# A change to a kernel

A Trainium2 kernel in raw Bass. Each change is traced through the code before it is run; then its result is given, and at the end why.

## The kernel

This version passes the check below. Parts that the changes do not touch are left out, as marked.

~~~python
from contextlib import ExitStack
import numpy as np
import concourse.bass as bass
from concourse import mybir
ALU = mybir.AluOpType
ACT = mybir.ActivationFunctionType
AX_X = mybir.AxisListType.X
F32 = mybir.dt.float32
F16 = mybir.dt.float16
BF16 = mybir.dt.bfloat16
U32 = mybir.dt.uint32
I32 = mybir.dt.int32
P = 128
BATCH, T, C = 8, 512, 128
TILES = T // P
NT = BATCH * TILES
H, D = 16, 8
WINDOW = 64
QB = WINDOW
HG = 4
ROWS = 32
E, HID = 8, 256
HC = HID // P
NS = 16
DG = P // NS
G = C // DG
QUARTER, QUARTERS = 32, C // 32
SUBS = G // QUARTERS
RANK = 64
EPS = 1e-5
DT_MIN, DT_MAX = 0.001, 0.1
UP = 1024.0
W_UP = {"w1": 16.0, "w2": 8.0, "w3": 16.0}
Y_UP = W_UP["w2"] * W_UP["w3"]
E_MAX = 0.1052
LOG_POLY = np.polynomial.chebyshev.Chebyshev.interpolate(
    lambda e: np.log1p(e) / e, 5, domain=[1e-9, E_MAX]).convert(kind=np.polynomial.Polynomial).coef
RSQRT_LINKS = 12
MOMENT_LINKS = 1 + RSQRT_LINKS
STAT_LINKS = 2 * MOMENT_LINKS
def rsqrt(dve, chained, v, y, t, first):
    chained(dve.tensor_scalar(v, v, EPS, None, ALU.add), first + 1)
    chained(dve.tensor_scalar(t.bitcast(I32), v.bitcast(I32), 1, None, ALU.logical_shift_right), first + 2)
    dve.tensor_scalar(y.bitcast(I32), t.bitcast(I32), -1.0, float(0x5F3759DF), ALU.mult, ALU.add)
    chained(dve.tensor_scalar(v, v, -0.5, None, ALU.mult), first + 3)
    for k in range(3):
        chained(dve.tensor_tensor(t, y, y, ALU.mult), first + 4 + 3 * k)
        chained(dve.tensor_tensor(t, t, v, ALU.mult), first + 5 + 3 * k)
        chained(dve.scalar_tensor_tensor(y, t, 1.5, y, ALU.add, ALU.mult), first + 6 + 3 * k)
def moments(dve, chained, st, mv, rstd, tmp, t0, end, link):
    for t in range(t0, min(end, NT)):
        ins = dve.bn_aggr(mv[:, t, :], st[:, t, :])
    chained(ins, link + 1)
    rsqrt(dve, chained, mv[:, t0:end, 1], rstd[:, t0:end, 0], tmp[:, t0:end], link + 1)
def attention(nc, sb, psum, sem, X, K, W, loaded, x_loaded, st_out):
    assert E == BATCH
    PAD = QB
    PART = NT // 4
    AHEAD = TILES
    st = sb("a_st", [P, NT, 6], F32)
    mv = sb("a_mv", [P, NT + AHEAD, 2], F32)
# ... lines 62 to 66 left out
    rot_cos = sb("a_rot_cos", [P, 2 * C], F32)
    rot_sin = sb("a_rot_sin", [P, 2 * C], F32)
    rot = sb("a_rot", [P, 2 * C], F32)
    qs = sb("a_qs", [P, TILES, H * ROWS], F16)
    ks = sb("a_ks", [P, TILES, H * ROWS], F16)
# ... lines 72 to 79 left out
    yT = sb("a_yT", [P, C], F32)
    psS = [psum(f"a_psS{r}", [P, 512], F32) for r in range(HG)]
    psA = psum("a_psA", [P, 512], F32)
    psD = psum("a_psD", [P, 2 * HG, P], F16)
    psT = psum("a_psT", [P, 512], F32)
    psY = psum("a_psY", [P, 512], F32)
    made = sem("a_made")
    stats_ready = sem("a_stats_ready")
    start = sem("a_start")
    xn_ready = sem("a_xn_ready")
    xT_up = sem("a_xT_up")
    xT_ready = sem("a_xT_ready")
    qkv_up = sem("a_qkv_up")
    v_ready = sem("a_v_ready")
    rope_ready = sem("a_rope_ready")
    rot_ready = sem("a_rot_ready")
    hi_ready = sem("a_hi_ready")
# ... lines 97 to 116 left out
    w_low = sem("a_w_low")
    dve_step = sem("a_dve_step")
    HEADS = 24
    def per_head(stack, slot):
        return stack[:, slot, :].rearrange("p (h r) -> p h r", r=ROWS)
    with nc.Block() as block:
        @block.gpsimd
        def _(pool):
            pool.memset(xnT[:, 0:PAD], 0.0).then_inc(start, 1)
            pool.memset(qkT[:, :, 0:PAD], 0.0).then_inc(start, 1)
            pool.memset(v_sb[:], 0.0).then_inc(start, 1)
            pool.memset(qs[:], 0.0).then_inc(start, 1)
            pool.memset(ks[:], 0.0).then_inc(start, 1)
            pool.wait_ge(start, 5)
            pool.memset(v_sb[:, :, :, D:D + 1], 1.0).then_inc(start, 1)
            pool.memset(ks[:].rearrange("p s (h r) -> p (s h) r", r=ROWS)[:, :, HEADS:HEADS + 1], 1.0).then_inc(start, 1)
            def stack(n, i):
                pool.wait_ge(rope_ready, (n + 1) * 3)
                pool.wait_ge(hi_ready, n * 2)
                pool.wait_ge(lo_ready, n * 2)
                pool.tensor_tensor(rot[:], rot_cos[:], rot_sin[:], ALU.add).then_inc(rot_ready, 1)
                pool.wait_ge(hi_ready, (n + 1) * 2)
                pool.wait_ge(rot_ready, n + 1)
                for half, out, lo in ((0, per_head(qs, i), 8), (1, per_head(ks, i), 16)):
                    pool.tensor_tensor(out[:, :, lo:lo + 8], rot[:, half * C:(half + 1) * C].rearrange("p (h d) -> p h d", d=D),
                                       out[:, :, 0:8], ALU.subtract).then_inc(lo_ready, 1)
            def low_weights(e, k, n):
                pool.wait_ge(w_high, e * 3 + (k + 1))
                w, h, lo = (x[:, e].rearrange("p a c -> p (a c)") if n == "w3" else x[:, e, :]
                            for x in (W[n], W[n + "h"], W[n + "l"]))
                pool.tensor_tensor(lo, w, h, ALU.subtract).then_inc(w_low, 1)
            for n in range(3):
                stack(n, n)
            with pool.Fori(0, BATCH) as b:
                for i in range(TILES):
                    stack(b * TILES + (i + 3), (i + 3) % TILES)
                    if i > 0:
                        low_weights(b, i - 1, ("w1", "w2", "w3")[i - 1])
            pool.wait_ge(w_low, 3 * E)
        @block.scalar
        def _(act):
            act.wait_ge(start, 7)
            def turned(n, ni):
                act.wait_ge(xT_up, n + 1)
                act.copy(xnT[:, PAD + ni * P:PAD + (ni + 1) * P], psT[:, 0:P]).then_inc(xT_ready, 1)
            def step(t, i, ends=True, takes=True, scores=True):
                c, n, ni, a, ai = t + 1, t + 2, (i + 2) % TILES, t + 3, (i + 3) % TILES
                def exponentials(r):
                    if takes:
                        act.wait_ge(pv_up, c)
                        act.wait_ge(s2_up, c * HG + (r + 1))
                        act.activation(prob[:, r, :], psS[r][:], ACT.Exp, scale=float(D) ** -0.5).then_inc(p_ready, 1)
                if scores:
                    act.wait_ge(st_up, n + 1)
                    act.copy(qkT[:, :, PAD + ni * P:PAD + (ni + 1) * P], psD[:]).then_inc(qkT_ready, 1)
                if ends:
                    act.wait_ge(pv_up, t + 1)
                    act.copy(yc[:], psY[:]).then_inc(yc_ready, 1)
                if takes:
                    act.wait_ge(q2_up, c + 1)
                    act.copy(q2T[:], psD[:, 0:HG, :]).then_inc(q2_ready, 1)
                exponentials(0)
                if ends:
                    act.wait_ge(yT_up, t + 1)
                    act.copy(yT[:], psT[:, 0:P]).then_inc(yT_ready, 1)
                exponentials(1)
                act.wait_ge(rope_ready, (a + 1) * 3)
                act.copy(v_sb[:, 2 * ai:2 * ai + 2, :, 0:D],
                         psA[:, 256:512].rearrange("p (w h d) -> p w h d", w=2, d=D)).then_inc(v_ready, 1)
                exponentials(2)
                exponentials(3)
                act.wait_ge(rot_ready, a + 1)
                for half, out in ((0, per_head(qs, ai)), (1, per_head(ks, ai)[:, :, 0:16])):
                    act.copy(out.rearrange("p h (a d) -> p h a d", a=2)[:, :, :, 0:D],
                             rot[:, half * C:(half + 1) * C].rearrange("p (h d) -> p h d", d=D).unsqueeze(2)
                             .broadcast_to([P, H, 2, D])).then_inc(hi_ready, 1)
                turned(a + 1, (ai + 1) % TILES)
            def high_weights(e, n):
                w, h = (x[:, e].rearrange("p a c -> p (a c)") if n == "w3" else x[:, e, :] for x in (W[n], W[n + "h"]))
                act.mul(h, w, W_UP[n])
                act.mul(w, w, W_UP[n]).then_inc(w_high, 1)
            turned(0, 0)
            step(-3, 1, False, False, False)
            step(-2, 2, False, False)
            step(-1, 3, False)
            act.wait_ge(loaded["w"][0], loaded["w"][1])
            with act.Fori(0, BATCH) as b:
                for i in range(TILES):
                    step(b * TILES + i, i)
                    if i < 3:
                        high_weights(b, ("w1", "w2", "w3")[i])
        @block.vector
        def _(dve):
            def chained(ins, value):
                ins.then_inc(dve_step, 1)
                dve.wait_ge(dve_step, value)
            def stats(t0, end):
                dve.wait_ge(x_loaded, 16 * (-(-end // PART)))
                for t in range(t0, end):
                    dve.bn_stats(st[:, t, :], X[:, t, :]).then_inc(stats_ready, 1)
                dve.wait_ge(stats_ready, end)
            dve.wait_ge(*loaded["a"])
            dve.tensor_copy(K["ident_bf"][:], K["ident"][:]).then_inc(made, 1)
            dve.tensor_copy(K["masks_bf"][:], K["masks"][:]).then_inc(made, 1)
            dve.memset(mv[:, NT:, :], 1.0)
            stats(0, PART)
            dve.memset(pad[:], 0.0)
            moments(dve, chained, st, mv, rstd, tmp, 0, PART, 0)
            def norm(n):
                dve.wait_ge(xT_up, n)
                dve.tensor_scalar(xn[:], X[:, n, :], mv[:, n, 0:1], rstd[:, n, :], ALU.subtract, ALU.mult).then_inc(xn_ready, 1)
            def step(t, i, ends=True, takes=True, scores=True):
                c, n, ni, a, ai = t + 1, t + 2, (i + 2) % TILES, t + 3, (i + 3) % TILES
                if ends:
                    y = psY[:].rearrange("p (r g d) -> p g r d", r=HG, d=ROWS)
                    dve.wait_ge(y_up, t + 1)
                    dve.reciprocal(rden[:].rearrange("p (g r) -> p g r", r=HG), y[:, :, :, D]).then_inc(rden_ready, 1)
                    dve.wait_ge(rden_ready, t + 1)
                    dve.wait_ge(yT_up, t)
                    dve.tensor_tensor(yn[:].rearrange("p (g r d) -> p g r d", r=HG, d=D), y[:, :, :, 0:D],
                                      rden[:].rearrange("p (g r) -> p g r", r=HG).unsqueeze(3)
                                      .broadcast_to([P, HG, HG, D]), ALU.mult).then_inc(yn_ready, 1)
                qk = psA[:, 0:256].rearrange("p (h a d) -> p h a d", a=2, d=4)
                crossed = rot_sin[:].rearrange("p (h a d) -> p h a d", a=2, d=4)
                cos = K["cos"][:, ai, :].unsqueeze(1).broadcast_to([P, 4 * H, 4])
                sin = K["sin"][:, ai, :].unsqueeze(1).broadcast_to([P, 2 * H, 4])
                nsin = K["nsin"][:, ai, :].unsqueeze(1).broadcast_to([P, 2 * H, 4])
                dve.wait_ge(qkv_up, a + 1)
                dve.wait_ge(rot_ready, a)
                dve.tensor_tensor(rot_cos[:].rearrange("p (h d) -> p h d", d=4),
                                  psA[:, 0:256].rearrange("p (h d) -> p h d", d=4), cos, ALU.mult).then_inc(rope_ready, 1)
                dve.tensor_tensor(crossed[:, :, 0, :], qk[:, :, 1, :], sin, ALU.mult).then_inc(rope_ready, 1)
                dve.tensor_tensor(crossed[:, :, 1, :], qk[:, :, 0, :], nsin, ALU.mult).then_inc(rope_ready, 1)
                norm(a + 1)
                if ends:
                    dve.wait_ge(out_up, t + 1)
                    dve.tensor_tensor(X[:, t, :], X[:, t, :], psT[:, 0:C], ALU.add).then_inc(x_done, 1)
                if scores:
                    for r in range(HG):
                        dve.wait_ge(s1_up, n * HG + (r + 1))
                        dve.tensor_reduce(mx[:].rearrange("p (g r) -> p g r", r=HG)[:, :, r],
                                          psS[r][:].rearrange("p (g k) -> p g k", g=HG), AX_X, ALU.max).then_inc(s1_used, 1)
                    dve.wait_ge(s1_used, (n + 1) * HG)
                    dve.tensor_scalar(per_head(qs, ni)[:, :, HEADS], mx[:], -1.0, None, ALU.mult).then_inc(m_ready, 1)
                if ends:
                    dve.wait_ge(x_done, t + 1)
                    dve.bn_stats(st_out[:, t, :], X[:, t, :])
            norm(0)
            step(-3, 1, False, False, False)
            stats(PART, NT)
            dve.memset(pad[:], 0.0)
            step(-2, 2, False, False)
            moments(dve, chained, st, mv, rstd, tmp, PART, NT + AHEAD, MOMENT_LINKS)
            step(-1, 3, False)
            with dve.Fori(0, BATCH) as b:
                for i in range(TILES):
                    step(b * TILES + i, i)
        @block.tensor
        def _(pe):
            pe.wait_ge(start, 7)
            pe.wait_ge(made, 2)
            def masked(bank, mask):
                pe.matmul(bank[:], K["ident_bf"][:], mask.unsqueeze(1).broadcast_to([P, HG, P]), start=True, stop=True)
            def turn(n, t=None):
                pe.wait_ge(xn_ready, n + 1)
                if t is not None:
                    pe.wait_ge(x_done, t + 1)
                else:
                    pe.wait_ge(xT_ready, n)
                pe.transpose(psT[:, 0:P], xn[:], K["ident"][:]).then_inc(xT_up, 1)
            def step(t, i, ends=True, takes=True, scores=True):
                c, ci, n, ni, a, ai = t + 1, (i + 1) % TILES, t + 2, (i + 2) % TILES, t + 3, (i + 3) % TILES
# ... lines 289 to 314 left out
                def probabilities(r):
                    pe.wait_ge(q2_ready, c + 1)
                    pe.wait_ge(s1_used, c * HG + (r + 1))
                    masked(psS[r], K["mask_k"][:, 0 if ci == 0 else 1, :])
                    for g in range(HG):
                        for j in range(2):
                            w = 2 * ci + j
                            last = pe.matmul(psS[r][:, g * P + QB * j:g * P + QB * (j + 1)],
                                             qkT[ROWS * r:ROWS * r + HEADS + 1, HG + g, QB * w:QB * w + P],
                                             q2T[ROWS * r:ROWS * r + HEADS + 1, g, QB * j:QB * (j + 1)],
                                             start=False, stop=True, skip_group_check=True)
                    last.then_inc(s2_up, 1)
                def values(r):
                    pe.wait_ge(v_ready, c + 1)
                    pe.wait_ge(yn_ready, c)
                    pe.wait_ge(p_ready, c * HG + (r + 1))
                    for j in range(2):
                        for g in range(HG):
                            last = pe.matmul(psY[ROWS * g:ROWS * (g + 1), r * P + QB * j:r * P + QB * (j + 1)],
                                             v_sb[:, 2 * ci + j, HG * g + r, :],
                                             prob[:, r, g * P + QB * j:g * P + QB * (j + 1)], start=True, stop=True)
                    if r == HG - 1:
                        last.then_inc(pv_up, 1)
# ... lines 338 to 350 left out
                if takes:
                    probabilities(0)
                    if ends:
                        pe.wait_ge(yn_ready, t + 1)
                        pe.transpose(psT[:, 0:P], yn[:], K["ident"][:]).then_inc(yT_up, 1)
                    probabilities(1)
                for r in range(HG):
# ... lines 358 to 366 left out
                    if takes and r < HG - 2:
                        probabilities(r + 2)
                if not takes:
                    turn(a + 1)
            turn(0)
            step(-3, 1, False, False, False)
            step(-2, 2, False, False)
            step(-1, 3, False)
            with pe.Fori(0, BATCH) as b:
                for i in range(TILES):
                    step(b * TILES + i, i)
def mixture(nc, sb, psum, sem, X, K, W, tag, st, st_out=None, x_out=None):
    pad = sb(tag + "pad", [P, 1], F32)
# ... lines 380 to 414 left out
    h_ready = sem(tag + "h_ready")
# ... lines 416 to 421 left out
    FRONT = 9
    UNITS = E * HC
    NORM, TURN, LOGITS, GATES = 1, 2, 3, 6
    with nc.Block() as block:
        @block.vector
        def _(dve):
            dve.sem_inc(y_used, 2)
            def chained(ins, value):
                ins.then_inc(dve_step, 1)
                dve.wait_ge(dve_step, value)
            def norms(b):
                dve.wait_ge(xT_up, b)
                for i in range(TILES):
                    t = b * TILES + i
                    ins = dve.tensor_scalar(xn[:, i, :], X[:, t, :], mv[:, t, 0:1], rstd[:, t, :],
                                            ALU.subtract, ALU.mult)
                ins.then_inc(xn_ready, 1)
# ... lines 439 to 451 left out
            def gates(b, slot):
                s0 = b * FRONT + STAT_LINKS
                dve.wait_ge(th_ready, b + 1)
                half = 0.5 / Y_UP
                chained(dve.tensor_scalar(w12[:, :, 0], th[:], half, half, ALU.mult, ALU.add), s0 + 5)
                chained(dve.tensor_scalar(w12[:, :, 1], th[:], -half, half, ALU.mult, ALU.add), s0 + 6)
                every = [P, TILES, 2, E]
                chained(dve.tensor_tensor(pick[:], K["iota"][:].unsqueeze(1).unsqueeze(1).broadcast_to(every),
                                          idf[:].unsqueeze(3).broadcast_to(every), ALU.is_equal), s0 + 7)
                chained(dve.tensor_tensor(pick[:], pick[:], w12[:].unsqueeze(3).broadcast_to(every), ALU.mult), s0 + 8)
                chained(dve.tensor_tensor(gate[:, slot, :, :], pick[:, :, 0, :], pick[:, :, 1, :], ALU.add), s0 + 9)
            def hidden(b, n):
                dve.wait_ge(su_ready, b * UNITS + (n + 1))
                dve.wait_ge(v_up, b * UNITS + (n + 1))
                if n >= 2:
                    dve.wait_ge(hl_ready, b * UNITS + (n - 1))
                dve.tensor_tensor(hf[:, n % 2, :], su[:, n % 2, :], psV[n % 2][:], ALU.mult).then_inc(h_ready, 1)
            def collect(b, e, slot):
                dve.wait_ge(y_up, b * E + (e + 1))
                dve.wait_ge(y_used, b * E + (e + 2))
                for i in range(TILES):
                    ins = dve.scalar_tensor_tensor(X[:, b * TILES + i, :], psY[e % 2][:, i * P:(i + 1) * P],
                                                   gate[:, slot, i, e:e + 1], X[:, b * TILES + i, :],
                                                   ALU.mult, ALU.add)
                ins.then_inc(y_used, 1)
# ... lines 477 to 502 left out
        def _(pool):
            def low_x(b, slot):
                pool.wait_ge(xT_ready, b * 2 + 2)
                pool.tensor_tensor(xl[:, slot, :], xnT[:], xh[:, slot, :], ALU.subtract).then_inc(xl_ready, 1)
            def low(b, n):
                pool.wait_ge(hh_ready, b * UNITS + (n + 1))
                pool.tensor_tensor(hl[:, n % 4, :], hf[:, n % 2, :], hh[:, n % 4, :], ALU.subtract).then_inc(hl_ready, 1)
            low_x(0, 0)
            for n in range(HC):
                low(0, n)
            with pool.Fori(0, BATCH // 2) as b2:
                for half in range(2):
                    for e in range(E):
                        for c in range(HC):
                            low(b2 * 2 + half, (e + 1) * HC + c)
                        if e == TURN:
                            low_x(b2 * 2 + (half + 1), (half + 1) % 2)
        @block.scalar
        def _(act):
            def turned(b, slot):
                act.wait_ge(xT_up, b + 1)
                act.wait_ge(xl_ready, b)
                act.copy(xnT[:], psT[:]).then_inc(xT_ready, 1)
                act.copy(xh[:, slot, :], psT[:]).then_inc(xT_ready, 1)
            def gap_tanh(b):
                act.wait_ge(gap_ready, b + 1)
                act.activation(th[:], gap[:], ACT.Tanh, scale=0.5).then_inc(th_ready, 1)
            def silu(b, n):
                act.wait_ge(u_up, b * UNITS + (n + 1))
                if n >= 2:
                    act.wait_ge(h_ready, b * UNITS + (n - 1))
                act.activation(su[:, n % 2, :], psU[n % 2][:], ACT.Silu, scale=1.0 / W_UP["w1"]).then_inc(su_ready, 1)
            def high(b, n):
                act.wait_ge(h_ready, b * UNITS + (n + 1))
                if n >= 4:
                    act.wait_ge(y_up, b * E + (n // HC - 1))
                elif n >= 2:
                    act.wait_ge(y_up, b * E)
                act.copy(hh[:, n % 4, :], hf[:, n % 2, :]).then_inc(hh_ready, 1)
            turned(0, 0)
            gap_tanh(0)
            for n in range(HC):
                silu(0, n)
                high(0, n)
            with act.Fori(0, BATCH // 2) as b2:
                for half in range(2):
                    b = b2 * 2 + half
                    for e in range(E):
                        for c in range(HC):
                            silu(b, (e + 1) * HC + c)
                        for c in range(HC):
                            high(b, (e + 1) * HC + c)
                        if e == TURN:
                            turned(b2 * 2 + (half + 1), (half + 1) % 2)
                        if e == LOGITS + 2:
                            gap_tanh(b2 * 2 + (half + 1))
        @block.tensor
        def _(pe):
            def turn(b):
                pe.wait_ge(xn_ready, b + 1)
                for i in range(TILES):
                    ins = pe.transpose(psT[:, i * P:(i + 1) * P], xn[:, i, :], K["ident"][:])
                ins.then_inc(xT_up, 1)
            def logits(b):
                pe.wait_ge(xT_ready, b * 2 + 1)
                for i in range(TILES):
                    ins = pe.matmul(psL[:, i * E:(i + 1) * E], xnT[:, i * P:(i + 1) * P], W["g"][:], start=True, stop=True)
                ins.then_inc(lg_up, 1)
            def thrice(out, wh, wl, slot):
                pe.matmul(out, wh, xh[:, slot, :], start=True, stop=False)
                pe.matmul(out, wh, xl[:, slot, :], start=False, stop=False)
                return pe.matmul(out, wl, xh[:, slot, :], start=False, stop=True)
            def up(b, e, slot):
                for c in range(HC):
                    n, ee, cols = e * HC + c, e % E, slice(c * P, (c + 1) * P)
                    if n >= 2:
                        pe.wait_ge(su_ready, b * UNITS + (n - 1))
                    thrice(psU[n % 2][:], W["w1h"][:, ee, cols], W["w1l"][:, ee, cols], slot).then_inc(u_up, 1)
                    if n >= 2:
                        pe.wait_ge(h_ready, b * UNITS + (n - 1))
                    thrice(psV[n % 2][:], W["w2h"][:, ee, cols], W["w2l"][:, ee, cols], slot).then_inc(v_up, 1)
            def down(b, e):
                pe.wait_ge(hl_ready, b * UNITS + (e + 1) * HC)
                pe.wait_ge(y_used, b * E + (e + 1))
                for i in range(TILES):
                    out = psY[e % 2][:, i * P:(i + 1) * P]
                    for c in range(HC):
                        s, tok = (e * HC + c) % 4, slice(i * P, (i + 1) * P)
                        pe.matmul(out, hh[:, s, tok], W["w3h"][:, e, c, :], start=(c == 0), stop=False)
                        pe.matmul(out, hh[:, s, tok], W["w3l"][:, e, c, :], start=False, stop=False)
                        ins = pe.matmul(out, hl[:, s, tok], W["w3h"][:, e, c, :], start=False, stop=(c == HC - 1))
                ins.then_inc(y_up, 1)
            turn(0)
            logits(0)
            pe.wait_ge(xl_ready, 1)
            up(0, 0, 0)
            with pe.Fori(0, BATCH // 2) as b2:
                for half in range(2):
                    b = b2 * 2 + half
                    for e in range(E):
                        if e == E - 1:
                            pe.wait_ge(xl_ready, b2 * 2 + (half + 2))
                        up(b, e + 1, half if e < E - 1 else (half + 1) % 2)
                        down(b, e)
                        if e == TURN - 1:
                            turn(b2 * 2 + (half + 1))
                        if e == LOGITS:
                            logits(b2 * 2 + (half + 1))
        if x_out is not None:
            @block.sync
            def _(sp):
                with sp.Fori(0, BATCH) as b:
                    sp.wait_ge(y_used, b * E + (E + 2))
                    sp.dma_start(x_out[:, bass.ds(b * TILES, TILES), :], X[:, bass.ds(b * TILES, TILES), :]).then_inc(stored, 16)
                sp.wait_ge(stored, 16 * BATCH)
def log_factors():
    roots = np.roots(LOG_POLY[::-1])
    real = [r.real for r in roots if abs(r.imag) < 1e-9]
    pairs = [(r.real, r.imag ** 2) for r in roots if r.imag > 1e-9]
    assert len(real) == 1 and len(pairs) == 2
    return float(LOG_POLY[-1]), float(real[0]), [(float(a), float(b)) for a, b in pairs]
def scan(nc, sb, psum, sem, X, K, W, loaded, st, st_out):
# ... lines 625 to 634 left out
    dx = sb("s_dx", [P, T], F32)
    halves = sb("s_halves", [P, 4, T], F16)
    spreads = sb("s_spreads", [P, 2, QUARTERS, T], F16)
    Brep = sb("s_Brep", [P, 2, T], F32)
    Crep = sb("s_Crep", [P, 2, T], F32)
    abar = sb("s_abar", [P, 4, T], F32)
    dbx = sb("s_dbx", [P, 2, T], F32)
    hst = sb("s_hst", [P, 4, T], F32)
    hc = sb("s_hc", [P, 8, T], F32)
    yT = sb("s_yT", [P, T], F32)
    lead, root, pairs = log_factors()
    D_diag = sb("s_D_diag", [P, P], F32)
    shift = sb("s_shift", [P, 3], F32)
    psE = [psum(f"s_psE{i}", [P, 512], F32) for i in range(2)]
    psX = [psum(f"s_psX{i}", [P, 512], F32) for i in range(4)]
# ... lines 650 to 652 left out
    made = sem("s_made")
# ... lines 654 to 659 left out
    hi_ready = sem("s_hi_ready")
# ... lines 661 to 665 left out
    dbx_ready = sem("s_dbx_ready")
    h_ready = sem("s_h_ready")
# ... lines 668 to 671 left out
    x_done = sem("s_x_done")
    dve_step = sem("s_dve_step")
    LINKS = 6
    MOVES = 16 * 4 * QUARTERS
    LAG = 6
    Y, OUT, ADD = G + LAG, G + LAG + 1, G + LAG + 1
    BODY = {"norm": 8, "turn": 12, "r": 13, "z": 14, "squares": 14, "deltas": (14, 15, 16, 17, 19), "high": 17, "B": 20, "C": 21}
    HEAD = {"norm": 0, "turn": 1, "r": 2, "z": 3, "squares": 3, "deltas": (3, 4, 5, 6, 7), "high": 6, "B": 4, "C": 5}
    FIRST = ADD + 1 - G
    assert FIRST == BODY["norm"] and FIRST > HEAD["deltas"][-1]
    def turns(eng, steps):
        steps(0, 0, 0, FIRST, 1, HEAD)
        with eng.Fori(0, BATCH // 2 - 1) as b2:
            for half in range(2):
                steps(b2 * 2 + half, half, FIRST, G + FIRST, b2 * 2 + (half + 2), BODY)
        steps(BATCH - 2, 0, FIRST, G + FIRST, None, {})
        steps(BATCH - 1, 1, FIRST, G + FIRST, None, {})
    def has(b, g):
        return not isinstance(b, int) or b * G + g < BATCH * G
    with nc.Block() as block:
        @block.vector
        def _(dve):
            dve.memset(shift[:, 0:1], -pairs[0][0])
            dve.memset(shift[:, 1:2], -pairs[1][0])
            dve.memset(shift[:, 2:3], pairs[1][1])
            dve.wait_ge(*loaded["s"])
            dve.tensor_scalar(D_diag[:], K["ident"][:], W["D"][:], None, ALU.mult).then_inc(made, 1)
            def chained(ins, value):
                ins.then_inc(dve_step, 1)
                dve.wait_ge(dve_step, value)
            def norms(b):
                dve.wait_ge(xT_up, b)
                for i in range(TILES):
                    t = b * TILES + i
                    ins = dve.tensor_scalar(xn[:, i, :], X[:, t, :], mv[:, t, 0:1], rstd[:, t, :],
                                            ALU.subtract, ALU.mult)
                ins.then_inc(xn_ready, 1)
            def deltas(b, slot, k):
                at = STAT_LINKS + b * LINKS
                if k == 0:
# ... lines 712 to 723 left out
                elif k == 4:
                    dve.wait_ge(hi_ready, b * 2 + 2)
                    dve.wait_ge(spreads_ready, b * MOVES)
                    for n, whole in enumerate((dlt, dx)):
                        dve.scalar_tensor_tensor(halves[:, 2 * n + 1, :], whole[:], UP, halves[:, 2 * n, :],
                                                 ALU.mult, ALU.subtract).then_inc(lo_ready, 1)
            def drive(b, g, slot):
                dve.wait_ge(x_up, b * G + (g + 1))
                if g % G == 0:
                    dve.wait_ge(proj_used, b * 4 + (g // G * 4 + 3))
                if g >= 2:
                    dve.wait_ge(h_ready, b * G + (g - 1))
                dve.tensor_tensor(dbx[:, g % 2, :], psX[g % 4][:], Brep[:, slot, :], ALU.mult).then_inc(dbx_ready, 1)
            def states(b, g):
                dve.wait_ge(a_ready, b * G + (g + 1))
                dve.wait_ge(dbx_ready, b * G + (g + 1))
                if g >= 4:
                    dve.wait_ge(hc_ready, b * G + (g - 3))
                dve.tensor_tensor_scan(hst[:, g % 4, :], abar[:, g % 4, :], dbx[:, g % 2, :], 0.0,
                                       ALU.mult, ALU.add).then_inc(h_ready, 1)
            def steps(b, half, first, end, n, at):
                for g in range(first, end):
                    if has(b, g):
                        drive(b, g, (half + g // G) % 2)
                    if g >= 1 and has(b, g - 1):
                        states(b, g - 1)
                    if g == at.get("norm"):
                        norms(n)
                    if g in at.get("deltas", ()):
                        deltas(n, (half if first else 1), at["deltas"].index(g))
                    if g == ADD:
                        dve.wait_ge(o_up, b + 1)
                        rows = X[:, bass.ds(b * TILES, TILES), :]
                        dve.tensor_tensor(rows, rows, psT[:].rearrange("p (i c) -> p i c", c=C), ALU.add).then_inc(x_done, 1)
                        dve.wait_ge(x_done, b + 1)
                        for i in range(TILES):
                            dve.bn_stats(st_out[:, b * TILES + i, :], X[:, b * TILES + i, :])
            moments(dve, chained, st, mv, rstd, tmp, 0, TILES, 0)
            norms(0)
            dve.wait_ge(A_ready, 1)
            dve.tensor_scalar(W["A"][:], W["A"][:], -1.0 / UP, None, ALU.mult).then_inc(A_ready, 1)
            moments(dve, chained, st, mv, rstd, tmp, TILES, NT, MOMENT_LINKS)
            for k in range(5):
# ... lines 767 to 769 left out
        def _(pool):
            def steps(b, half, first, end, n, at):
                for g in range(first, end):
                    if not has(b, g):
                        break
                    pool.wait_ge(h_ready, b * G + (g + 1))
                    if g % G == 0:
                        pool.wait_ge(proj_used, b * 4 + (g // G * 4 + 4))
                    if g >= 8:
                        pool.wait_ge(gathered, b * SUBS + (g // QUARTERS - 1))
                    pool.tensor_tensor(hc[:, g % 8, :], hst[:, g % 4, :], Crep[:, (half + g // G) % 2, :],
                                       ALU.mult).then_inc(hc_ready, 1)
            turns(pool, steps)
        @block.sync
        def _(sp):
            def move(b, slot):
                for n, ready, count in ((0, hi_ready, 1), (2, hi_ready, 2), (1, lo_ready, 1), (3, lo_ready, 2)):
                    sp.wait_ge(ready, b * 2 + count)
                    for q in range(QUARTERS):
                        sp.dma_start(spreads[QUARTER * n:QUARTER * (n + 1), slot, q, :],
                                     halves[QUARTER * q:QUARTER * (q + 1), n, :]).then_inc(spreads_ready, 16)
            move(0, 0)
            with sp.Fori(0, BATCH // 2 - 1) as b2:
                for half in range(2):
                    move(b2 * 2 + (half + 1), (half + 1) % 2)
            move(BATCH - 1, 1)
            sp.wait_ge(spreads_ready, BATCH * MOVES)
        @block.scalar
        def _(act):
            act.wait_ge(*loaded["s"])
            act.activation(W["A"][:], W["A"][:], ACT.Exp).then_inc(A_ready, 1)
            def turned(b, slot):
                act.wait_ge(xT_up, b + 1)
                act.copy(xnT[:, slot, :], psT[:]).then_inc(xT_ready, 1)
            def projected(b, slot, k):
                act.wait_ge(proj_up, b * 4 + (k + 1))
                if k == 0:
                    ins = act.copy(rT[:], psT[0:RANK, :])
                elif k == 1:
                    act.wait_ge(lo_ready, b * 2)
                    ins = act.activation(ez[:], psT[:], ACT.Exp, bias=W["dtb"][:])
                elif k == 2:
                    ins = act.mul(Brep[:, slot, :], psT[:], 1.0 / UP)
                else:
                    ins = act.copy(Crep[:, slot, :], psT[:])
                ins.then_inc(proj_used, 1)
            def squares(b):
                act.wait_ge(dve_step, STAT_LINKS + b * LINKS + 1)
                act.wait_ge(made, 1)
                act.activation(sq[:, 0, :], ez[:], ACT.Square, bias=shift[:, 0:1])
                act.activation(sq[:, 1, :], ez[:], ACT.Square, bias=shift[:, 1:2]).then_inc(sq_ready, 1)
                act.wait_ge(sq_ready, b * 2 + 1)
                act.activation(sq[:, 1, :], sq[:, 1, :], ACT.Identity, bias=shift[:, 2:3]).then_inc(sq_ready, 1)
            def high(b):
                for n, whole in enumerate((dlt, dx)):
                    act.wait_ge(dve_step, STAT_LINKS + b * LINKS + 5 + n)
                    act.wait_ge(spreads_ready, b * MOVES)
                    act.mul(halves[:, 2 * n, :], whole[:], UP).then_inc(hi_ready, 1)
            def steps(b, half, first, end, n, at):
                slot = (half if first else 1)
                for g in range(first, end):
                    if has(b, g):
                        act.wait_ge(e_up, b * G + (g + 1))
                        if g >= 4:
                            act.wait_ge(h_ready, b * G + (g - 3))
                        act.activation(abar[:, g % 4, :], psE[g % 2][:], ACT.Exp, scale=W["A"][:, g % G:g % G + 1]).then_inc(a_ready, 1)
                    if g == at.get("turn"):
                        if first:
                            act.wait_ge(gathered, b * SUBS + 1)
                        turned(n, slot)
                    for k, part in enumerate(("r", "z", "B", "C")):
                        if g == at.get(part):
                            if first and part == "C":
                                act.wait_ge(hc_ready, b * G + G)
                            projected(n, slot, k)
                    if g == at.get("squares"):
                        squares(n)
                    if g == at.get("high"):
                        high(n)
                    if g == Y:
                        act.wait_ge(gathered, b * SUBS + SUBS)
                        act.copy(yT[:], psY[:]).then_inc(y_ready, 1)
            turned(0, 0)
            for k in range(4):
# ... lines 854 to 860 left out
        def _(pe):
            pe.wait_ge(*loaded["s"])
            pe.wait_ge(made, 1)
            def turn(b, o=None):
                pe.wait_ge(xn_ready, b + 1)
                if o is not None:
                    pe.wait_ge(x_done, o)
                else:
                    pe.wait_ge(proj_used, b * 4)
                for i in range(TILES):
                    ins = pe.transpose(psT[:, i * P:(i + 1) * P], xn[:, i, :], K["ident"][:])
                ins.then_inc(xT_up, 1)
            def project(b, slot, k):
                if k == 0:
                    pe.wait_ge(xT_ready, b + 1)
                pe.wait_ge(proj_used, b * 4 + k)
                if k == 0:
                    ins = pe.matmul(psT[0:RANK, :], W["xpT"][:], xnT[:, slot, :], start=True, stop=True)
                elif k == 1:
                    ins = pe.matmul(psT[:], W["dtT"][:], rT[:], start=True, stop=True)
                else:
                    ins = pe.matmul(psT[:], W["BT" if k == 2 else "CT"][:], xnT[:, slot, :], start=True, stop=True)
                ins.then_inc(proj_up, 1)
            def spread(b, g, slot):
                q, sub = g % QUARTERS, g % G // QUARTERS
                if g % G == 0:
                    pe.wait_ge(spreads_ready, (b + (g // G + 1)) * MOVES)
                if g >= 2:
                    pe.wait_ge(a_ready, b * G + (g - 1))
                if g >= 4:
                    pe.wait_ge(dbx_ready, b * G + (g - 3))
                for rows, bank, up in ((slice(0, P // 2), psE[g % 2], e_up), (slice(P // 2, P), psX[g % 4], x_up)):
                    pe.matmul(bank[:], K["sel"][rows, sub * P:(sub + 1) * P], spreads[rows, slot, q, :],
                              start=True, stop=True).then_inc(up, 1)
            def gather(b, g, slot):
                pe.wait_ge(hc_ready, b * G + (g + QUARTERS))
                if g % G == 0:
                    pe.wait_ge(y_ready, b + g // G)
                    pe.matmul(psY[:], D_diag[:], xnT[:, slot, :], start=True, stop=True)
                for k in range(g, g + QUARTERS):
                    q, sub = k % QUARTERS, k % G // QUARTERS
                    ins = pe.matmul(psY[QUARTER * q:QUARTER * (q + 1), :], K["selT"][:, sub * QUARTER:(sub + 1) * QUARTER],
                                    hc[:, k % 8, :], start=False, stop=True, skip_group_check=True)
                ins.then_inc(gathered, 1)
            def steps(b, half, first, end, n, at):
                for g in range(first, end):
                    if has(b, g):
                        spread(b, g, (half + g // G) % 2)
                    k = g - LAG
                    if k >= 0 and k % QUARTERS == QUARTERS - 1 and has(b, k):
                        gather(b, k - (QUARTERS - 1), (half + k // G) % 2)
                    if g == at.get("turn"):
                        turn(n, b if first else None)
                    for k, part in enumerate(("r", "z", "B", "C")):
                        if g == at.get(part):
                            project(n, (half if first else 1), k)
                    if g == OUT:
                        pe.wait_ge(y_ready, b + 1)
                        if n is not None:
                            pe.wait_ge(proj_used, (b + 3) * 4)
                        for i in range(TILES):
                            ins = pe.transpose(psT[:, i * P:(i + 1) * P], yT[:, i * P:(i + 1) * P], K["ident"][:])
                        ins.then_inc(o_up, 1)
# ... lines 924 to 927 left out
def build(nc, x_in, x_out, dram, phases=4):
    with ExitStack() as outer:
        def keep(name, shape, dt):
            return outer.enter_context(nc.sbuf_tensor(name, shape, dt))
        def sem(name):
            return outer.enter_context(nc.semaphore(name))
        X = keep("X", [P, NT + TILES, C], F32)
        K = {n: keep("k_" + n, list(s), dt) for n, s, dt in (
# ... lines 936 to 938 left out
        ident_bf = keep("ident_bf", [P, P], BF16)
        masks_bf = keep("masks_bf", [P, 2, 2, P], BF16)
        W = {n: keep("w_" + n, list(s), F32) for n, s in (
# ... lines 942 to 947 left out
        groups = {
            "a": ("ident", "masks", "ident16", "qkvT", "cos", "sin", "nsin", "projT"),
            "w": ("w1", "w2", "w3", "g", "iota"),
            "s": ("A", "D", "dtb", "xpT", "dtT", "BT", "CT", "sel", "selT"),
        }
        loaded = {g: (sem("loaded_" + g), 16 * len(names)) for g, names in groups.items()}
        x_loaded = sem("x_loaded")
        st = [keep(f"st{k}", [P, NT, 6], F32) for k in range(2)]
        with nc.Block() as block:
            xin = x_in.rearrange("(t p) c -> p t c", p=P)
            @block.sync
            def _(sp):
                def load(names, signal):
                    for n in names:
                        sp.dma_start((K[n] if n in K else W[n])[:], dram[n]).then_inc(signal, 16)
                for q in range(4):
                    part = slice(q * NT // 4, (q + 1) * NT // 4)
                    sp.dma_start(X[:, part, :], xin[:, part, :]).then_inc(x_loaded, 16)
                    if q == 0:
                        load(groups["a"], loaded["a"][0])
                for g in "ws":
                    load(groups[g], loaded[g][0])
            @block.vector
            def _(dve):
                dve.memset(X[:, NT:NT + TILES, :], 0.0)
        K["ident_bf"] = ident_bf
        K["masks_bf"], K["mask_q"], K["mask_k"] = masks_bf, masks_bf[:, 0], masks_bf[:, 1]
        def stage(n, fn, *args):
            if phases < n:
                return
            with ExitStack() as ctx:
                def sb(name, shape, dt):
                    return ctx.enter_context(nc.sbuf_tensor(name, shape, dt))
                def psum(name, shape, dt):
                    return ctx.enter_context(nc.psum_tensor(name, shape, dt))
                fn(nc, sb, psum, sem, X, K, W, *args)
        xo = x_out.rearrange("(t p) c -> p t c", p=P)
        stage(1, attention, loaded, x_loaded, st[0])
        stage(2, mixture, "f_", st[0], st[1])
        stage(3, scan, loaded, st[1], st[0])
        stage(4, mixture, "g_", st[0], None, xo)
        if phases < 4:
            stored = sem("stored")
            with nc.Block() as block:
                @block.sync
                def _(sp):
                    sp.dma_start(xo, X[:, 0:NT, :]).then_inc(stored, 16)
                    sp.wait_ge(stored, 16)
def constants():
    f = np.float32
# ... lines 998 to 1009 left out
    NEG = -1e30
    sel = (p[:, :, None] % QUARTER == DG * np.arange(SUBS)[None, :, None] + k[:, None, :] // NS)
    sel_t = (np.arange(QUARTER)[None, None, :] == DG * np.arange(SUBS)[None, :, None] + p[:, :, None] // NS)
    return {
# ... lines 1014 to 1016 left out
        "iota": np.tile(np.arange(E, dtype=f), (P, 1)),
        "sel": sel.reshape(P, SUBS * P).astype(np.float16), "selT": sel_t.reshape(P, SUBS * QUARTER).astype(f),
    }
PHASES = 4
def kernel(**inputs):
# ... lines 1022 to 1024 left out
    lay = {
# ... lines 1026 to 1033 left out
        "BT": np.tile(a["L0_attn_b_B_proj_w"].T, (1, DG)), "CT": np.tile(a["L0_attn_b_C_proj_w"].T, (1, DG)),
# ... lines 1035 to 1038 left out
    dram = {n[:-5]: nc.dram_tensor(n, v.shape, mybir.dt.from_np(v.dtype), kind="ExternalInput").ap() for n, v in arrays.items()}
    out = nc.dram_tensor("out_dram", (BATCH * T, C), F32, kind="ExternalOutput").ap()
# ... lines 1041 to 1044 left out
~~~

## The check

Each version is built for the chip and then run in the instruction-level simulator with its race detector on. The run must end, and the outputs must be finite and agree with the reference within bounds. A version can fail by a data race, a semaphore race, a deadlock, NaN or inf, wrong values, a read of memory that it has not written, or a refusal by the build. The simulator fills memory that was never written with NaN and refuses most reads of bytes that still belong to an earlier tile.

## Change 1, to the kernel above

~~~diff
--- before.py
+++ after.py
@@ -52,7 +52,7 @@
         ins = dve.bn_aggr(mv[:, t, :], st[:, t, :])
     chained(ins, link + 1)
     rsqrt(dve, chained, mv[:, t0:end, 1], rstd[:, t0:end, 0], tmp[:, t0:end], link + 1)
-def attention(nc, sb, psum, sem, X, K, W, loaded, x_loaded, st_out):
+def attention(nc, sb, psum, sem, X, K, W, x_in, dram, groups, loaded, st_out):
     assert E == BATCH
     PAD = QB
     PART = NT // 4
@@ -83,6 +83,8 @@
     psD = psum("a_psD", [P, 2 * HG, P], F16)
     psT = psum("a_psT", [P, 512], F32)
     psY = psum("a_psY", [P, 512], F32)
+    x_first = sem("a_x_first")
+    x_rest = sem("a_x_rest")
     made = sem("a_made")
     stats_ready = sem("a_stats_ready")
     start = sem("a_start")
@@ -120,8 +122,21 @@
     def per_head(stack, slot):
         return stack[:, slot, :].rearrange("p (h r) -> p h r", r=ROWS)
     with nc.Block() as block:
+        @block.sync
+        def _(sp):
+            xin = x_in.rearrange("(t p) c -> p t c", p=P)
+            def load(group):
+                for n in groups[group]:
+                    sp.dma_start((K[n] if n in K else W[n])[:], dram[n]).then_inc(loaded[group][0], 16)
+            for t in range(0, NT, PART):
+                sp.dma_start(X[:, t:t + PART, :], xin[:, t:t + PART, :]).then_inc(x_first if t == 0 else x_rest, 16)
+                if t == 0:
+                    load("a")
+            load("w")
+            load("s")
         @block.gpsimd
         def _(pool):
+            pool.memset(X[:, NT:, :], 0.0)
             pool.memset(xnT[:, 0:PAD], 0.0).then_inc(start, 1)
             pool.memset(qkT[:, :, 0:PAD], 0.0).then_inc(start, 1)
             pool.memset(v_sb[:], 0.0).then_inc(start, 1)
@@ -132,11 +147,15 @@
             pool.memset(ks[:].rearrange("p s (h r) -> p (s h) r", r=ROWS)[:, :, HEADS:HEADS + 1], 1.0).then_inc(start, 1)
             def stack(n, i):
                 pool.wait_ge(rope_ready, (n + 1) * 3)
-                pool.wait_ge(hi_ready, n * 2)
                 pool.wait_ge(lo_ready, n * 2)
                 pool.tensor_tensor(rot[:], rot_cos[:], rot_sin[:], ALU.add).then_inc(rot_ready, 1)
+                for half, out in ((0, per_head(qs, i)), (1, per_head(ks, i)[:, :, 0:16])):
+                    cos, sin = (x[:, half * C:(half + 1) * C].rearrange("p (h d) -> p h d", d=D).unsqueeze(2)
+                                .broadcast_to([P, H, 2, D]) for x in (rot_cos, rot_sin))
+                    pool.tensor_tensor(out.rearrange("p h (a d) -> p h a d", a=2)[:, :, :, 0:D], cos, sin,
+                                       ALU.add).then_inc(hi_ready, 1)
+                pool.wait_ge(rot_ready, n + 1)
                 pool.wait_ge(hi_ready, (n + 1) * 2)
-                pool.wait_ge(rot_ready, n + 1)
                 for half, out, lo in ((0, per_head(qs, i), 8), (1, per_head(ks, i), 16)):
                     pool.tensor_tensor(out[:, :, lo:lo + 8], rot[:, half * C:(half + 1) * C].rearrange("p (h d) -> p h d", d=D),
                                        out[:, :, 0:8], ALU.subtract).then_inc(lo_ready, 1)
@@ -185,11 +204,6 @@
                          psA[:, 256:512].rearrange("p (w h d) -> p w h d", w=2, d=D)).then_inc(v_ready, 1)
                 exponentials(2)
                 exponentials(3)
-                act.wait_ge(rot_ready, a + 1)
-                for half, out in ((0, per_head(qs, ai)), (1, per_head(ks, ai)[:, :, 0:16])):
-                    act.copy(out.rearrange("p h (a d) -> p h a d", a=2)[:, :, :, 0:D],
-                             rot[:, half * C:(half + 1) * C].rearrange("p (h d) -> p h d", d=D).unsqueeze(2)
-                             .broadcast_to([P, H, 2, D])).then_inc(hi_ready, 1)
                 turned(a + 1, (ai + 1) % TILES)
             def high_weights(e, n):
                 w, h = (x[:, e].rearrange("p a c -> p (a c)") if n == "w3" else x[:, e, :] for x in (W[n], W[n + "h"]))
@@ -211,14 +225,11 @@
                 ins.then_inc(dve_step, 1)
                 dve.wait_ge(dve_step, value)
             def stats(t0, end):
-                dve.wait_ge(x_loaded, 16 * (-(-end // PART)))
                 for t in range(t0, end):
                     dve.bn_stats(st[:, t, :], X[:, t, :]).then_inc(stats_ready, 1)
                 dve.wait_ge(stats_ready, end)
-            dve.wait_ge(*loaded["a"])
-            dve.tensor_copy(K["ident_bf"][:], K["ident"][:]).then_inc(made, 1)
-            dve.tensor_copy(K["masks_bf"][:], K["masks"][:]).then_inc(made, 1)
             dve.memset(mv[:, NT:, :], 1.0)
+            dve.wait_ge(x_first, 16)
             stats(0, PART)
             dve.memset(pad[:], 0.0)
             moments(dve, chained, st, mv, rstd, tmp, 0, PART, 0)
@@ -242,7 +253,7 @@
                 sin = K["sin"][:, ai, :].unsqueeze(1).broadcast_to([P, 2 * H, 4])
                 nsin = K["nsin"][:, ai, :].unsqueeze(1).broadcast_to([P, 2 * H, 4])
                 dve.wait_ge(qkv_up, a + 1)
-                dve.wait_ge(rot_ready, a)
+                dve.wait_ge(hi_ready, a * 2)
                 dve.tensor_tensor(rot_cos[:].rearrange("p (h d) -> p h d", d=4),
                                   psA[:, 0:256].rearrange("p (h d) -> p h d", d=4), cos, ALU.mult).then_inc(rope_ready, 1)
                 dve.tensor_tensor(crossed[:, :, 0, :], qk[:, :, 1, :], sin, ALU.mult).then_inc(rope_ready, 1)
@@ -262,7 +273,11 @@
                     dve.wait_ge(x_done, t + 1)
                     dve.bn_stats(st_out[:, t, :], X[:, t, :])
             norm(0)
+            dve.wait_ge(*loaded["a"])
+            dve.tensor_copy(K["ident_bf"][:], K["ident"][:]).then_inc(made, 1)
+            dve.tensor_copy(K["masks_bf"][:], K["masks"][:]).then_inc(made, 1)
             step(-3, 1, False, False, False)
+            dve.wait_ge(x_rest, 16 * (NT // PART - 1))
             stats(PART, NT)
             dve.memset(pad[:], 0.0)
             step(-2, 2, False, False)
@@ -274,7 +289,7 @@
         @block.tensor
         def _(pe):
             pe.wait_ge(start, 7)
-            pe.wait_ge(made, 2)
+            pe.wait_ge(*loaded["a"])
             def masked(bank, mask):
                 pe.matmul(bank[:], K["ident_bf"][:], mask.unsqueeze(1).broadcast_to([P, HG, P]), start=True, stop=True)
             def turn(n, t=None):
@@ -370,6 +385,7 @@
                     turn(a + 1)
             turn(0)
             step(-3, 1, False, False, False)
+            pe.wait_ge(made, 2)
             step(-2, 2, False, False)
             step(-1, 3, False)
             with pe.Fori(0, BATCH) as b:
@@ -638,7 +654,7 @@
     Brep = sb("s_Brep", [P, 2, T], F32)
     Crep = sb("s_Crep", [P, 2, T], F32)
     abar = sb("s_abar", [P, 4, T], F32)
-    dbx = sb("s_dbx", [P, 2, T], F32)
+    dbx = sb("s_dbx", [P, 4, T], F32)
     hst = sb("s_hst", [P, 4, T], F32)
     hc = sb("s_hc", [P, 8, T], F32)
     yT = sb("s_yT", [P, T], F32)
@@ -675,7 +691,7 @@
     MOVES = 16 * 4 * QUARTERS
     LAG = 6
     Y, OUT, ADD = G + LAG, G + LAG + 1, G + LAG + 1
-    BODY = {"norm": 8, "turn": 12, "r": 13, "z": 14, "squares": 14, "deltas": (14, 15, 16, 17, 19), "high": 17, "B": 20, "C": 21}
+    BODY = {"norm": 8, "turn": 12, "r": 13, "z": 14, "squares": 14, "deltas": (14, 15, 16, 17, 19), "high": 17, "B": 19, "C": 20}
     HEAD = {"norm": 0, "turn": 1, "r": 2, "z": 3, "squares": 3, "deltas": (3, 4, 5, 6, 7), "high": 6, "B": 4, "C": 5}
     FIRST = ADD + 1 - G
     assert FIRST == BODY["norm"] and FIRST > HEAD["deltas"][-1]
@@ -731,15 +747,15 @@
                 dve.wait_ge(x_up, b * G + (g + 1))
                 if g % G == 0:
                     dve.wait_ge(proj_used, b * 4 + (g // G * 4 + 3))
-                if g >= 2:
-                    dve.wait_ge(h_ready, b * G + (g - 1))
-                dve.tensor_tensor(dbx[:, g % 2, :], psX[g % 4][:], Brep[:, slot, :], ALU.mult).then_inc(dbx_ready, 1)
+                if g >= 4:
+                    dve.wait_ge(h_ready, b * G + (g - 3))
+                dve.tensor_tensor(dbx[:, g % 4, :], psX[g % 4][:], Brep[:, slot, :], ALU.mult).then_inc(dbx_ready, 1)
             def states(b, g):
                 dve.wait_ge(a_ready, b * G + (g + 1))
                 dve.wait_ge(dbx_ready, b * G + (g + 1))
                 if g >= 4:
                     dve.wait_ge(hc_ready, b * G + (g - 3))
-                dve.tensor_tensor_scan(hst[:, g % 4, :], abar[:, g % 4, :], dbx[:, g % 2, :], 0.0,
+                dve.tensor_tensor_scan(hst[:, g % 4, :], abar[:, g % 4, :], dbx[:, g % 4, :], 0.0,
                                        ALU.mult, ALU.add).then_inc(h_ready, 1)
             def steps(b, half, first, end, n, at):
                 for g in range(first, end):
@@ -951,25 +967,7 @@
             "s": ("A", "D", "dtb", "xpT", "dtT", "BT", "CT", "sel", "selT"),
         }
         loaded = {g: (sem("loaded_" + g), 16 * len(names)) for g, names in groups.items()}
-        x_loaded = sem("x_loaded")
         st = [keep(f"st{k}", [P, NT, 6], F32) for k in range(2)]
-        with nc.Block() as block:
-            xin = x_in.rearrange("(t p) c -> p t c", p=P)
-            @block.sync
-            def _(sp):
-                def load(names, signal):
-                    for n in names:
-                        sp.dma_start((K[n] if n in K else W[n])[:], dram[n]).then_inc(signal, 16)
-                for q in range(4):
-                    part = slice(q * NT // 4, (q + 1) * NT // 4)
-                    sp.dma_start(X[:, part, :], xin[:, part, :]).then_inc(x_loaded, 16)
-                    if q == 0:
-                        load(groups["a"], loaded["a"][0])
-                for g in "ws":
-                    load(groups[g], loaded[g][0])
-            @block.vector
-            def _(dve):
-                dve.memset(X[:, NT:NT + TILES, :], 0.0)
         K["ident_bf"] = ident_bf
         K["masks_bf"], K["mask_q"], K["mask_k"] = masks_bf, masks_bf[:, 0], masks_bf[:, 1]
         def stage(n, fn, *args):
@@ -982,7 +980,7 @@
                     return ctx.enter_context(nc.psum_tensor(name, shape, dt))
                 fn(nc, sb, psum, sem, X, K, W, *args)
         xo = x_out.rearrange("(t p) c -> p t c", p=P)
-        stage(1, attention, loaded, x_loaded, st[0])
+        stage(1, attention, x_in, dram, groups, loaded, st[0])
         stage(2, mixture, "f_", st[0], st[1])
         stage(3, scan, loaded, st[1], st[0])
         stage(4, mixture, "g_", st[0], None, xo)
~~~

### Trace

**Step 1, the diff in order.**
- `attention` takes `x_in, dram, groups` in place of `x_loaded`. Semaphores `x_first` and `x_rest` are new.
- A sync block inside `attention` issues all loads. Pool gains `memset(X[:, NT:, :])`.
- Pool's `stack` drops the early wait on `hi_ready` and writes the high parts of `qs`/`ks` itself. ACT loses those copies and its wait on `rot_ready`.
- `stats` loses its load wait. DVE waits on `x_first`, later `x_rest`, and makes `ident_bf`/`masks_bf` after `norm(0)`.
- DVE's rope waits on `hi_ready >= 2a` instead of `rot_ready >= a`.
- PE starts on `loaded["a"]` and waits on `made` after `step(-3)`.
- Scan: `dbx` has 4 slots, and `drive`/`states` indices follow. `BODY` moves B from 20 to 19 and C from 21 to 20.
- `build` drops the loading block and `x_loaded`.

**Step 2, the load counts.** NT = 32 and PART = 8 give loads at t = 0, 8, 16, 24. The first adds 16 to `x_first`, the other three 48 to `x_rest`. `wait_ge(x_first, 16)` and `wait_ge(x_rest, 16 * (32 // 8 - 1))` = 48 each demand the full total, so no partial mixture of DMAs meets either. Group "a" has 8 names, and its wait is 128, again the total. The Trainium skill's DMA page says only the full increments mean the data landed, and that is what is waited for.

Which X rows are read before `x_rest`? `stats(0, 8)`, `norm(0)` and, in `step(-3)`, a = 0, `norm(1)`. All lie in rows 0..7. `stats(8, 32)` follows the wait. Group "w" is still awaited by ACT before `high_weights`, and "s" by the scan's engines. `K[n] if n in K else W[n]` resolves because `K` gains only `ident_bf` and mask names.

**Step 3, the unsignalled Pool memset.** Does DVE's read of X rows 32..35 follow it? The first such read is `norm(32)` in `step(28)`, behind `wait_ge(xT_up, 32)`. PE began with `wait_ge(start, 7)`, and those seven increments come from Pool memsets issued after the X memset. The GPSIMD page makes an instruction complete only when all eight cores signal, and each core works in order, so a later completion covers the earlier memset. The chain is memset, `start`, PE, `xT_up`, DVE. The loads write rows 0..31 only.

**Step 4, `made` and PE's start.** `turn(0)` uses `K["ident"]`, covered by PE's `loaded["a"]`. `masked` reads `ident_bf` and the masks; could it run in `step(-3)`? That call passes `takes=False, scores=False`, and `probabilities(0)` is under `takes`. The scoring lines are left out, partly in `step`; the printed flags put the first scores in `step(-2)`, after `pe.wait_ge(made, 2)`. DVE issues both copies before its `step(-3)`, behind `loaded["a"]`, which also covers `cos`, `sin`, `nsin`. There is no cycle: `turn(0)` needs only `norm(0)`, which precedes the copies.

**Step 5, the new Pool adds.** For n = 0, i = 0: `rope_ready >= 3`, `lo_ready >= 0`, `rot` written, then two adds. The `qs` view has a = 2 halves of 16 and takes columns 0:8 and 16:24; the `ks` view `[:, :, 0:16]` takes 0:8 and 8:16. Those are the cells ACT wrote. Low parts go to 8:16 and 16:24, so no overlap, and column 24 is untouched. Inputs are `[P, 16, 2, 8]` with a zero step in dim 2, equal to the output shape. Partition plus three free dims is the rank of DVE's `yn` product too; all operands are SBUF, legal for Pool. The f32 sum rounded to F16 is the same value as copying `rot`.

Before the low subtraction, `rot_ready >= n+1` and `hi_ready >= 2(n+1)` cover both its inputs. Rewriting `rot` at n+1 waits on `lo_ready >= 2(n+1)`; Pool's subtractions are its only remaining readers, since ACT's are gone.

**Step 6, the reuse of `qs`/`ks` slots.** Tile a overwrites the slot of tile a−4. With t = 5: a = 8, slot 0, formerly tile 4. Tile 4 was scored as n in step 2 and requeried as c in step 3. Is Pool held behind those PE reads without ACT? Pool waits `rope_ready >= 27`, DVE's rope waits `qkv_up >= 9`, and PE issues that projection in step 5. PE matmuls complete in program order, by the TensorE page, so the step 3 reads are done. Initial memsets are behind `start >= 5` on Pool itself. Closed by `dve.wait_ge(qkv_up, a + 1)`.

**Step 7, `rot_cos`/`rot_sin`.** At tile a the readers of tile a−1 are the `rot` add and both high adds. `hi_ready >= 2a` needs both high adds; the `rot` add precedes them on Pool. By itself the old `rot_ready >= a` would not have been enough, and the line was changed accordingly. Stack count: 3 + 32 = 35, DVE steps −3..31 also 35. No circular wait from the stacks' own waits: of the other engines' work, stack a−1 itself waits only for rope a−1.

**Step 8, ACT without its wait.** What remained behind it is `turned(a + 1)`, which overwrites the `xnT` slot of tile a−3. It waits `xT_up >= a+2`, a PE transpose later than the projections of a−3 and a−2. ACT also still waits `rope_ready >= 3(a+1)` before the `v_sb` copy. Nothing else leaned on `rot_ready`.

**Step 9, `dbx`.** G = 16. `drive(g)` writes slot g%4, last read by `states(g-4)`, and waits `h_ready >= g-3`, i.e. states 0..g−4. At g = 4 that is 1; at g = 19, 16; at g = 23, 20. DVE issues `states(g-4)` at step g−3, earlier, so no hang. `dbx` adds 4 KiB per partition; the full total cannot be formed from the printed lines. PSUM reuse of `psX` keeps `dbx_ready >= g-3`.

**Step 10, B at 19 and C at 20.** B for batch b+2 overwrites `Brep[half]`, read by `drive(b, 0..15)`. Is drive 15 finished? At g = 19 ACT first waits `h_ready >= b*16 + 16`, which includes states 15, which waited `dbx_ready >= b*16 + 16`. At 18 it would be 15, and DVE issues drive 15 before states 14, so that would serve too. C keeps `hc_ready >= b*G + G`, which covers Pool's reads of `Crep[half]`.

Hang? Pool's g = 12..15 need `gathered >= +2`, posted by PE at g = 13. PE's C at 20 needs `proj_used` 4n+3 from ACT's step 19, which needs DVE step 16 and spread 19, both earlier. ACT's z is at 14, before B, and OUT at 23 waits for all four projections. Some `deltas` lines are left out; every printed overwrite of `psT` waits on `proj_used`.

**Step 11, weighing.** No fault was found. The riskiest new access is ACT's write of `Brep[half]` at g = 19, closed by `act.wait_ge(h_ready, b * G + (g - 3))`; next is Pool's high write, closed through `qkv_up`. Remaining doubt lies in the hidden part of `step` and in hidden waits. The forecast is a pass.

Verdict before the run: it passes the check (chance of passing: 85 in 100).

### Result

The version passed the check.

## Why change 1 passed

A near version failed with a semaphore race:

~~~text
SemaphoreRace: DVE (I-477) waits for semaphore $103 x_loaded >= 16, which can be met by SP (I-52) (incremented it to 16) and also by SP (I-63) (incremented it to 64): on hardware the wait may pass after either.
~~~

From that version to this one (the hunks that bear on the fault; 4 others are left out):

~~~diff
--- before.py
+++ after.py
@@ -84,4 +84,6 @@
     psT = psum("a_psT", [P, 512], F32)
     psY = psum("a_psY", [P, 512], F32)
+    x_first = sem("a_x_first")
+    x_rest = sem("a_x_rest")
     made = sem("a_made")
     stats_ready = sem("a_stats_ready")
@@ -121,6 +123,19 @@
         return stack[:, slot, :].rearrange("p (h r) -> p h r", r=ROWS)
     with nc.Block() as block:
+        @block.sync
+        def _(sp):
+            xin = x_in.rearrange("(t p) c -> p t c", p=P)
+            def load(group):
+                for n in groups[group]:
+                    sp.dma_start((K[n] if n in K else W[n])[:], dram[n]).then_inc(loaded[group][0], 16)
+            for t in range(0, NT, PART):
+                sp.dma_start(X[:, t:t + PART, :], xin[:, t:t + PART, :]).then_inc(x_first if t == 0 else x_rest, 16)
+                if t == 0:
+                    load("a")
+            load("w")
+            load("s")
         @block.gpsimd
         def _(pool):
+            pool.memset(X[:, NT:, :], 0.0)
             pool.memset(xnT[:, 0:PAD], 0.0).then_inc(start, 1)
             pool.memset(qkT[:, :, 0:PAD], 0.0).then_inc(start, 1)
@@ -210,9 +226,9 @@
                 dve.wait_ge(dve_step, value)
             def stats(t0, end):
-                dve.wait_ge(x_loaded, 16 * (-(-end // PART)))
                 for t in range(t0, end):
                     dve.bn_stats(st[:, t, :], X[:, t, :]).then_inc(stats_ready, 1)
                 dve.wait_ge(stats_ready, end)
             dve.memset(mv[:, NT:, :], 1.0)
+            dve.wait_ge(x_first, 16)
             stats(0, PART)
             dve.memset(pad[:], 0.0)
@@ -262,4 +278,5 @@
             dve.tensor_copy(K["masks_bf"][:], K["masks"][:]).then_inc(made, 1)
             step(-3, 1, False, False, False)
+            dve.wait_ge(x_rest, 16 * (NT // PART - 1))
             stats(PART, NT)
             dve.memset(pad[:], 0.0)
@@ -951,23 +968,5 @@
         }
         loaded = {g: (sem("loaded_" + g), 16 * len(names)) for g, names in groups.items()}
-        x_loaded = sem("x_loaded")
         st = [keep(f"st{k}", [P, NT, 6], F32) for k in range(2)]
-        with nc.Block() as block:
-            xin = x_in.rearrange("(t p) c -> p t c", p=P)
-            @block.sync
-            def _(sp):
-                def load(names, signal):
-                    for n in names:
-                        sp.dma_start((K[n] if n in K else W[n])[:], dram[n]).then_inc(signal, 16)
-                for q in range(4):
-                    part = slice(q * NT // 4, (q + 1) * NT // 4)
-                    sp.dma_start(X[:, part, :], xin[:, part, :]).then_inc(x_loaded, 16)
-                    if q == 0:
-                        load(groups["a"], loaded["a"][0])
-                for g in "ws":
-                    load(groups[g], loaded[g][0])
-            @block.vector
-            def _(dve):
-                dve.memset(X[:, NT:NT + TILES, :], 0.0)
         K["ident_bf"] = ident_bf
         K["masks_bf"], K["mask_q"], K["mask_k"] = masks_bf, masks_bf[:, 0], masks_bf[:, 1]
~~~

The place most easily broken is the first read of X. `stats(0, PART)` now runs before `dve.wait_ge(*loaded["a"])`, so only its own load wait guards rows 0..7.

The near version kept one semaphore, `x_loaded`, for all four X loads, and waited for 16 of 64. The message says `x_loaded >= 16` can be met by SP (I-52), which incremented it to 16, and by SP (I-63), which incremented it to 64. A pass on a count filled in part by a later load does not show that all of rows 0..7 have landed.

Here `x_first` receives only the t = 0 load and is awaited at 16, its total. `x_rest` receives the other three and is awaited at 48, their total, before `stats(PART, NT)`.

The rule comes from the message, and the Trainium skill's DMA page agrees: DMAs need not complete in issue order, and increments of two loads in flight can fill one count.

The starting kernel has the same wait of 16. There `dve.wait_ge(*loaded["a"])` stood in front of it, on loads issued after the first X load; likely that is what the checker accepted. By the page, a load's increment lands only after every earlier write of the same SDMA engine, so those loads cover the first X load where they run on all of its engines; their shapes are left out, so the printed lines do not settle that. A chip was not run.

The other moved waits hold too: `hi_ready, a * 2` covers Pool's new reads of `rot_cos` and `rot_sin`, and ACT's `h_ready` wait covers `Brep`.

The trace in hindsight. The forecast was right. Step 2 decided it: both X semaphores are awaited at their full totals, 16 and 48, which is what the near version lacked. It did not note that moving the `loaded["a"]` wait had left the first X read with no other guard.

Step 10 is false in "every printed overwrite of `psT` waits on `proj_used`": `turn` with `o` waits on `x_done`, and `OUT` waits on `proj_used` only when `n is not None`.

Steps 4, 6 and 8 rested partly on left-out lines of `step`, for the first scores and the projection's place. The pass settles that about the space for `dbx`, and those doubts for the simulator only.

To carry over. When a wait is moved later so that a read starts sooner, check whether the read's own wait asks for only part of a semaphore shared by several DMAs. A DMA group that is awaited separately needs its own semaphore, awaited at its full total, unless an earlier wait already covers the increments that the wait counts, or the increments that the wait does not count are ordered after the wait or after the increments that it counts.
